# A change to a kernel

A Trainium2 kernel in raw Bass. Each change is traced through the code before it is run; then its result is given, and at the end why.

## The inputs

The reference program's inputs, by name, type and shape:

~~~text
x: float32 [8, 128, 512]
itok_B_2_6: int32 [8]
L0_cond_W_gate: float32 [1376, 512]
L0_cond_W_up: float32 [1376, 512]
L0_cond_W_down: float32 [512, 1376]
L0_cond_A_gate: float32 [1, 16, 16, 512]
L0_cond_B_gate: float32 [1, 16, 1376, 16]
L0_cond_A_up: float32 [1, 16, 16, 512]
L0_cond_B_up: float32 [1, 16, 1376, 16]
L0_cond_A_down: float32 [1, 16, 16, 1376]
L0_cond_B_down: float32 [1, 16, 512, 16]
L0_ffn_ln_w: float32 [512]
L0_ffn_gate_w: float32 [1792, 512]
L0_ffn_up_w: float32 [1792, 512]
L0_ffn_down_w: float32 [512, 1792]
~~~

## The kernel

This version passes the check below.

~~~python
from contextlib import ExitStack
import concourse.bass as bass
from concourse import mybir
TOK, H, R, RANK, B = 1024, 512, 16, 16, 8
P = 128
KT = H // P
FC, FF = 11, 14
NT = FC + FF
PAIRS = B // 2
CH = 512
PT = 2 * P
KS = 96
CR = 1376 - (FC - 1) * P
SHORT = 1
ORDER_B = [ft for ft in range(FC) if ft != SHORT] + [SHORT]
ORDER_E = list(range(FF))
NORM_EPS = 1e-5
LORA_SCALE = 0.5
WARM = 12
B_CUTS = (0, 3 * 2 * P, 5 * 2 * P, FC * 2 * P)
def build(nc, xT_in, x_in, idx_in, wgu_in, wd_in, agu_in, bgu_in, ad_in, bd_in, lnw_in, out):
    f32, f32r, i32 = mybir.dt.float32, mybir.dt.float32r, mybir.dt.int32
    ALU, ACT = mybir.AluOpType, mybir.ActivationFunctionType
    ds = bass.ds
    ctx = ExitStack()
    with ctx:
        def sb(name, shape, dt, where=ctx):
            return where.enter_context(nc.sbuf_tensor(name, shape, dt))
        def sem(name):
            return ctx.enter_context(nc.semaphore(name))
        raw_gu = sb("raw_gu", [P, 2, 2, H], f32)
        raw_d = sb("raw_d", [P, 2, H], f32)
        wgu = sb("wgu", [P, 2, 2, 2, H], f32r)
        xT = sb("xT", [P, 2, KT, TOK], f32r)
        wd = sb("wd", [P, FF * 2 * H], f32r)
        pb = sb("pb", [P, FF * 2 * PT], f32r)
        tok = sb("tok", [P, 4, H], f32)
        silu = sb("silu", [P, 2, CH], f32)
        tadd = sb("tadd", [32, PT], f32)
        tsum = sb("tsum", [32, PT], f32)
        own = sb("own", [P, 4], f32)
        ident = sb("ident", [P, P], f32)
        lnw = sb("lnw", [P, KT], f32)
        stat = sb("stat", [P, 8], f32)
        idx = sb("idx", [1, B], i32)
        with ExitStack() as early:
            act_c = sb("act_c", [P, FC * TOK], f32, early)
            ad = sb("ad", [P, FC, P], f32r, early)
            ad_raw = sb("ad_raw", [P, B, FC * RANK], f32, early)
        act_f = sb("act_f", [P, FF * TOK], f32)
        wd_t = wd[:, :].rearrange("p (t s h) -> p t s h", t=FF, s=2)
        pb_t = pb[:, :].rearrange("p (t s n) -> p t s n", t=FF, s=2)
        wsh = wd[:, 3 * 2 * H:11 * 2 * H].rearrange("p (q g s k m) -> p q g s k m", q=PAIRS, g=2, s=2, k=KT)
        stack = wd[0:KS, 11 * 2 * H:13 * 2 * H].rearrange("p (y q m) -> p y q m", y=2, q=PAIRS)
        bgu = pb[:, 0:4 * FC * P].rearrange("p (s m) -> p s m", s=2)
        tgu01 = wd[0:KS, 13 * 2 * H:14 * 2 * H].rearrange("p (q g n) -> p q g n", q=2, g=2)
        tgu23 = pb[0:KS, 12 * 2 * PT:14 * 2 * PT].rearrange("p (q g n) -> p q g n", q=2, g=2)
        tgu_chunk = (tgu01, tgu23)
        def tgu(q):
            return tgu_chunk[q // 2][:, q % 2]
        def t_rows(chunk, row, g, b):
            return tgu_chunk[chunk][row:row + 32, :, g, b * P:b * P + P]
        ad_hl = ad[:, :, :].rearrange("p t (s b r) -> p t s b r", s=2, b=4)
        agu_raw = act_c[:, 3 * TOK:4 * TOK].rearrange("p (b g k r) -> p b g k r", b=B, g=2, k=KT)
        bgu_raw = act_c[:, 4 * TOK:4 * TOK + 2 * FC * P]
        x_raw = act_c[:, 7 * TOK:11 * TOK].rearrange("p (k n) -> p k n", k=KT)
        bd_raw = raw_gu[CR:P, :, :, :].rearrange("p y g h -> p (y g) h")
        bank = [ctx.enter_context(nc.psum_tensor(f"bank{i}", [P, CH], f32)) for i in range(8)]
        T_BANK = bank[4]
        Y_BANK = [bank[5], bank[7]]
        TR_BANK = bank[6]
        Z_BANK = [bank[4], bank[5]]
        def t_psum(chunk, g, b):
            return bank[4 + 2 * chunk + g][CR:P, :].rearrange("p (q b n) -> p q b n", q=2, b=2)[:, :, b, :]
        s_idx = sem("idx_loaded")
        s_lnw = sem("lnw_loaded")
        s_const = sem("consts_made")
        s_memset = sem("memset_done")
        s_x_ld = [[sem(f"x_loaded_{c}{k}") for k in range(KT if c == 0 else 2)] for c in range(2)]
        s_w0_ld = [sem("gate0_loaded"), sem("up0_loaded")]
        s_w_ld = [sem("w_loaded_even"), sem("w_loaded_odd")]
        s_wd_ld = [sem("wd_loaded_even"), sem("wd_loaded_odd")]
        s_agu_ld, s_bgu_ld = [sem(f"agu_loaded_{q}") for q in range(PAIRS)], [sem("bgu_loaded_0"), sem("bgu_loaded_1")]
        s_ad_ld, s_bd_ld = sem("ad_loaded"), sem("bd_loaded")
        s_st_a, s_st_v = sem("stack_by_scalar"), sem("stack_by_vector")
        s_hi = {n: sem(f"{n}_hi") for n in ("x", "w", "wd", "agu", "bgu", "ad", "bd", "act", "nx", "t")}
        s_split = {n: sem(f"{n}_split") for n in ("x", "w", "wd", "agu", "bgu", "ad", "bd", "act", "nx")}
        s_gate, s_up = sem("gate_ready"), sem("up_ready")
        s_silu, s_act = sem("silu_done"), sem("act_done")
        s_t, s_tadd, s_tsum, s_tsplit = (sem(n) for n in ("t_ready", "tadd_done", "tsum_done", "t_split"))
        s_pb_used = sem("act_pair_used")
        s_y = sem("y_ready")
        s_ss, s_var, s_std, s_inv = (sem(n) for n in ("squares_done", "var_done", "std_done", "inv_done"))
        s_newton = sem("newton_steps")
        s_warm = sem("warm_operand_made")
        s_tcopy = sem("t_copied")
        s_proj0 = sem("tile_0_projected")
        s_kept = [sem("short_chunk_0_kept"), sem("short_chunk_1_kept")]
        s_gsum, s_usum = sem("short_gate_summed"), sem("short_up_summed")
        s_y_taken = sem("y_taken")
        s_tr, s_nraw = sem("transposed"), sem("nraw_done")
        s_xr_ld, s_out = [sem("xrow_loaded_0"), sem("xrow_loaded_1")], [sem("out_stored_0"), sem("out_stored_1")]
        block = ctx.enter_context(nc.Block())
        def v32(ap):
            return ap.bitcast(f32)
        short_raw = raw_gu[:, 1, :, :].rearrange("p g (k m) -> p g k m", k=KT)[:, :, :, 0:CR]
        kept = act_c[0:CR, TOK:3 * TOK].rearrange("p (g n) -> p g n", g=2)
        def a_part(b, part):
            col = CR + RANK * (b % 2)
            return wsh[:, b // 2, :, part, :, col:col + RANK]
        def w_loads(i, c):
            return i + (c + 1) // 2
        def wd_loads(i, c):
            return i + c // 2 + 1
        def over_tiles(eng, first, last, body):
            twos = (last - first + 1) // 2
            if twos > 1:
                with eng.Fori(0, twos) as i:
                    body(i, first)
                    body(i, first + 1)
                first += 2 * twos
            for c in range(first, last + 1):
                body(0, c)
        @block.sync
        def _(sp):
            def load_w(i, c):
                n = 2 * i + c
                if isinstance(n, int) and n == 2:
                    sp.wait_ge(s_split["w"], 2)
                elif not (isinstance(n, int) and n < 2):
                    sp.wait_ge(s_split["w"], 2 * n)
                sp.dma_start(raw_gu[:, c % 2, :, :], wgu_in[ds(n, 1), :, :].rearrange(
                    "o p (g f) -> (o p) g f", g=2)).then_inc(s_w_ld[c % 2], 16)
            def load_wd(i, c):
                n = 2 * i + c
                if not (isinstance(n, int) and n < 2):
                    sp.wait_ge(s_split["wd"], n - 1)
                sp.dma_start(raw_d[:, c % 2, :], wd_in[ds(n, 1), :, :].rearrange(
                    "o p h -> (o p) h")).then_inc(s_wd_ld[c % 2], 16)
            sp.dma_start(idx[:, :], idx_in[:, :]).then_inc(s_idx, 16)
            sp.dma_start(raw_gu[:, 0, 0, :], wgu_in[0, :, 0:H]).then_inc(s_w0_ld[0], 16)
            for k in range(KT):
                sp.dma_start(x_raw[:, k, 0:CH], xT_in[:, k, 0:CH]).then_inc(s_x_ld[0][k], 16)
            sp.dma_start(raw_gu[:, 0, 1, :], wgu_in[0, :, H:2 * H]).then_inc(s_w0_ld[1], 16)
            for k in range(0, KT, 2):
                sp.dma_start(x_raw[:, k:k + 2, CH:TOK], xT_in[:, k:k + 2, CH:TOK]).then_inc(s_x_ld[1][k // 2], 16)
            load_w(0, 1)
            sp.wait_ge(s_idx, 16)
            which = []
            for b in range(B):
                which.append(sp.value_load(idx[0:1, b:b + 1], min_val=0, max_val=R - 1))
                sp.dma_start(agu_raw[:, b], agu_in[ds(which[b], 1)].rearrange(
                    "o p (g k r) -> (o p) g k r", g=2, k=KT)).then_inc(s_agu_ld[b // 2], 16)
            def load_b(part, lo, hi):
                for b in range(B):
                    sp.dma_start(bgu_raw[RANK * b:RANK * b + RANK, lo:hi],
                                 bgu_in[ds(which[b], 1), :, lo:hi].rearrange("o r m -> (o r) m")
                                 ).then_inc(s_bgu_ld[part], 16)
            load_w(0, 2)
            load_b(0, 0, B_CUTS[1])
            load_b(1, B_CUTS[1], B_CUTS[3])
            load_wd(0, 0)
            load_wd(0, 1)
            sp.dma_start(lnw[:, :], lnw_in[:, :]).then_inc(s_lnw, 16)
            def tile_loads(i, c):
                load_w(i, c + 1)
                load_wd(i, c)
            over_tiles(sp, 2, FC - 2, tile_loads)
            load_w(0, FC)
            for b in range(B):
                sp.dma_start(ad_raw[:, b, :], ad_in[ds(which[b], 1)].rearrange("o p f -> (o p) f")
                             ).then_inc(s_ad_ld, 16)
            load_wd(0, FC - 1)
            sp.wait_ge(s_split["w"], 2 * FC + 4)
            for b in range(B):
                row = RANK * (b % 2)
                sp.dma_start(bd_raw[row:row + RANK, b // 2, :],
                             bd_in[ds(which[b], 1)].rearrange("o r h -> (o r) h")).then_inc(s_bd_ld, 16)
            sp.wait_ge(s_split["bd"], 2)
            load_w(0, FC + 1)
            load_wd(0, FC)
            sp.wait_ge(s_split["bd"], PAIRS)
            over_tiles(sp, FC + 1, NT - 2, tile_loads)
            load_wd(0, NT - 1)
            for t in range(2):
                sp.wait_ge(s_y_taken, 8)
                sp.dma_start(tok[:, 2 + t, :], x_in[t * P:t * P + P, :]).then_inc(s_xr_ld[t], 16)
            def store(q, t):
                sp.wait_ge(s_y_taken, 2 * q + t + 9)
                sp.dma_start(out[ds(q * PT + t * P, P), :], tok[:, 2 + t, :]).then_inc(s_out[t], 16)
            with sp.Fori(0, PAIRS - 1) as q:
                for t in range(2):
                    store(q, t)
                    sp.wait_ge(s_out[t], 16 * q + 16)
                    sp.dma_start(tok[:, 2 + t, :], x_in[ds(q * PT + PT + t * P, P), :]).then_inc(s_xr_ld[t], 16)
            for t in range(2):
                store(PAIRS - 1, t)
            for t in range(2):
                sp.wait_ge(s_out[t], 16 * PAIRS)
        @block.gpsimd
        def _(pool):
            nc.gpsimd.memset(ident[:, :], 0.0).then_inc(s_memset, 1)
            nc.gpsimd.memset(own[:, :], LORA_SCALE).then_inc(s_memset, 1)
            nc.gpsimd.memset(v32(ad[:, :, :]), 0.0).then_inc(s_const, 1)
            pool.wait_ge(s_memset, 2)
            nc.gpsimd.affine_select(out=ident[:, :], in_=ident[:, :], compare_op=ALU.not_equal, fill=1.0,
                                    base=0, pattern=[[-1, P]], channel_multiplier=1).then_inc(s_const, 1)
            for col, row in ((0, 0), (2, CR)):
                first, second = own[:, col:col + 1], own[:, col + 1:col + 2]
                nc.gpsimd.affine_select(out=first, in_=first, compare_op=ALU.is_ge, fill=0.0, base=row + RANK - 1,
                                        pattern=[[0, 1]], channel_multiplier=-1).then_inc(s_const, 1)
                nc.gpsimd.affine_select(out=second, in_=second, compare_op=ALU.is_ge, fill=0.0, base=-row - RANK,
                                        pattern=[[0, 1]], channel_multiplier=1).then_inc(s_const, 1)
        @block.scalar
        def _(a):
            def hi(name, out, raw):
                nc.scalar.activation(out, raw, ACT.Copy).then_inc(s_hi[name], 1)
            def hi_x(c):
                for k in range(KT):
                    if c == 0 or k % 2 == 0:
                        a.wait_ge(s_x_ld[c][k // (1 + c)], 16)
                    hi("x", xT[:, 0, k, c * CH:(c + 1) * CH], x_raw[:, k, c * CH:(c + 1) * CH])
            def hi_w(i, c):
                a.wait_ge(s_w_ld[c % 2], 16 * w_loads(i, c))
                if not (isinstance(i, int) and c <= 2):
                    a.wait_ge(s_up, 4 * i + 2 * c - 2)
                for g in range(2):
                    hi("w", wgu[:, c % 2, g, 0, :], raw_gu[:, c % 2, g, :])
            def stack_b(i, c):
                for q in range(PAIRS):
                    ins = nc.scalar.activation(stack[0:32, c % 2, q], v32(bgu[32 * q:32 * q + 32, 0, ds(
                        (2 * i + c) * 2 * P, 2 * P)]), ACT.Copy)
                ins.then_inc(s_st_a, 1)
            def hi_b(part):
                cols = slice(B_CUTS[part], B_CUTS[part + 1])
                if part < 2:
                    a.wait_ge(s_bgu_ld[part], 16 * B)
                hi("bgu", bgu[:, 0, cols], bgu_raw[:, cols])
            def hi_wd(i, c, base, rows=P):
                a.wait_ge(s_wd_ld[c % 2], 16 * wd_loads(i, c))
                hi("wd", wd[0:rows, ds((2 * i + c - base) * 2 * H, H)], raw_d[0:rows, c % 2, :])
            def do_silu(i, c, chunk):
                n = 2 * i + c
                a.wait_ge(s_gate, 2 * n + chunk + 1)
                if not (isinstance(n, int) and n < 1):
                    a.wait_ge(s_act, 2 * n - 2 + chunk + 1)
                nc.scalar.activation(silu[:, chunk, :], bank[2 * chunk][:, :], ACT.Silu).then_inc(s_silu, 1)
            def t_gate_up(chunk):
                for g in range(2):
                    a.wait_ge(s_t, 4 * chunk + g + 3)
                    for b in range(2):
                        ins = nc.scalar.activation(t_rows(chunk, 0, g, b), t_psum(chunk, g, b), ACT.Copy,
                                                   scale=own[CR:P, b + 2:b + 3])
                    ins.then_inc(s_hi["t"], 1)
                a.wait_ge(s_hi["t"], 2 * chunk + 2)
                nc.scalar.activation(tgu_chunk[chunk][32:64], v32(tgu_chunk[chunk][0:32]), ACT.Copy
                                     ).then_inc(s_tcopy, 1)
            def act_pair(q, places, act, before):
                order = ORDER_E if act is act_f else ORDER_B
                for at in places:
                    ft = order[at]
                    if before is not None and at == len(order) - 1:
                        a.wait_ge(s_y, 2 * q + (8 if act is act_f else 0))
                    elif before is not None:
                        a.wait_ge(s_pb_used, before + at + 1)
                    rows = CR if act is act_c and ft == SHORT else P
                    hi("act", pb_t[0:rows, ft, 0, :], act[0:rows, ds(q * PT + ft * TOK, PT)])
            def ad_pair(q):
                for b in range(2):
                    ins = nc.scalar.activation(ad_hl[:, :, 0, b, :], ad_raw[:, ds(2 * q + b, 1), :].rearrange(
                        "p o (t r) -> p (o t) r", r=RANK), ACT.Copy)
                ins.then_inc(s_hi["ad"], 1)
            a.wait_ge(s_warm, 2)
            nc.scalar.activation(stat[:, 1:2], stat[:, 0:1], ACT.Silu).then_inc(s_var, 1)
            a.wait_ge(s_w0_ld[0], 16)
            hi("w", wgu[:, 0, 0, 0, :], raw_gu[:, 0, 0, :])
            hi_x(0)
            a.wait_ge(s_w0_ld[1], 16)
            hi("w", wgu[:, 0, 1, 0, :], raw_gu[:, 0, 1, :])
            hi_x(1)
            def hi_short(q):
                a.wait_ge(s_w_ld[1], 16)
                hi("w", wsh[:, q, :, 0, :, 0:CR], short_raw)
                a.wait_ge(s_agu_ld[q], 32)
                for b in (2 * q, 2 * q + 1):
                    hi("agu", a_part(b, 0), agu_raw[:, b])
            for q in range(PAIRS):
                hi_short(q)
            a.wait_ge(s_proj0, 1)
            hi_w(0, 2)
            def short_silu(chunk):
                a.wait_ge(s_gsum, chunk + 1)
                a.wait_ge(s_act, chunk + 1)
                nc.scalar.activation(silu[0:CR, chunk, :], kept[:, 0, chunk * CH:chunk * CH + CH], ACT.Silu
                                     ).then_inc(s_silu, 1)
            hi_b(0)
            a.wait_ge(s_hi["bgu"], 1)
            stack_b(0, 0)
            a.wait_ge(s_const, 6)
            t_gate_up(0)
            stack_b(0, 1)
            do_silu(0, 0, 0)
            hi_wd(0, 0, 0)
            hi_wd(0, 1, 0, CR)
            t_gate_up(1)
            for g in range(2):
                ins = nc.scalar.activation(kept[:, g, CH:TOK], bank[6 + g][0:CR, :], ACT.Copy)
            ins.then_inc(s_kept[1], 1)
            a.wait_ge(s_up, 2)
            stack_b(0, 2)
            do_silu(0, 0, 1)
            hi_b(1)
            short_silu(0)
            short_silu(1)
            def tile(i, c, base):
                hi_w(i, c + 1)
                if base == 0:
                    stack_b(i, c + 1)
                hi_wd(i, c, base)
                do_silu(i, c, 0)
                do_silu(i, c, 1)
            a.wait_ge(s_hi["bgu"], 2)
            tile(0, 2, 0)
            hi_b(2)
            a.wait_ge(s_hi["bgu"], 3)
            over_tiles(a, 3, FC - 2, lambda i, c: tile(i, c, 0))
            hi_w(0, FC)
            hi_wd(0, FC - 1, 0)
            do_silu(0, FC - 1, 0)
            a.wait_ge(s_st_a, FC)
            a.wait_ge(s_st_v, FC)
            a.wait_ge(s_ad_ld, 16 * B)
            ad_pair(0)
            a.wait_ge(s_act, 2 * FC - 1)
            act_pair(0, range(FC), act_c, None)
            do_silu(0, FC - 1, 1)
            a.wait_ge(s_bd_ld, 16 * B)
            def norm(q, t):
                m = 2 * q + t
                a.wait_ge(s_y, m + 1)
                nc.scalar.activation(silu[:, 0, :], Y_BANK[t][:, :], ACT.Square,
                                     accum_out=stat[:, 0:1]).then_inc(s_ss, 1)
                a.wait_ge(s_var, m + 2)
                nc.scalar.activation(stat[:, 2:3], stat[:, 1:2], ACT.Sqrt).then_inc(s_std, 1)
            def hi_nx(q, t):
                m = 2 * q + t
                a.wait_ge(s_nraw, m + 1)
                hi("nx", xT[:, 0, :, ds(m * P, P)], silu[:, 1, :].rearrange("p (k n) -> p k n", k=KT))
            def pair_b(q, last):
                a.wait_ge(s_t, 2 * PAIRS + q + 1)
                nc.scalar.activation(tadd[:, :], T_BANK[64:96, 0:PT], ACT.Copy).then_inc(s_tadd, 1)
                hi("bd", wd_t[CR:P, SHORT, 0, :], bd_raw[:, ds(q, 1), :].rearrange("p o h -> p (o h)"))
                a.wait_ge(s_tsum, q + 1)
                for b in range(2):
                    half = slice(b * P, b * P + P)
                    ins = nc.scalar.activation(pb_t[CR:P, SHORT, 0, half], tsum[:, half], ACT.Copy,
                                               scale=own[0:32, b:b + 1])
                ins.then_inc(s_hi["t"], 1)
                if not last:
                    ad_pair(q + 1)
                    act_pair(q + 1, range(0, 4), act_c, q * (FC - 1))
                norm(q, 0)
                if not last:
                    act_pair(q + 1, range(4, FC), act_c, q * (FC - 1))
                norm(q, 1)
                hi_nx(q, 0)
                hi_nx(q, 1)
            with a.Fori(0, PAIRS - 1) as q:
                pair_b(q, False)
            pair_b(PAIRS - 1, True)
            do_silu(0, FC, 0)
            hi_w(0, FC + 1)
            hi_wd(0, FC, FC)
            do_silu(0, FC, 1)
            over_tiles(a, FC + 1, NT - 2, lambda i, c: tile(i, c, FC))
            hi_wd(0, NT - 1, FC)
            do_silu(0, NT - 1, 0)
            a.wait_ge(s_act, 2 * NT - 1)
            act_pair(0, range(FF), act_f, None)
            do_silu(0, NT - 1, 1)
            a.wait_ge(s_act, 2 * NT)
            with a.Fori(1, PAIRS) as q:
                act_pair(q, range(FF), act_f, PAIRS * (FC - 1) + (q - 1) * (FF - 1))
        @block.vector
        def _(v):
            def sub(out, raw, part):
                return nc.vector.tensor_tensor(out, raw, v32(part), ALU.subtract)
            def lo(name, count, out, raw, part):
                v.wait_ge(s_hi[name], count)
                sub(out, raw, part).then_inc(s_split[name], 1)
            def lo_x(c):
                for k in range(KT):
                    cols = slice(c * CH, (c + 1) * CH)
                    lo("x", KT * c + k + 1, xT[:, 1, k, cols], x_raw[:, k, cols], xT[:, 0, k, cols])
            def lo_w(i, c, g):
                count = 4 * i + 2 * c + g + (1 if isinstance(i, int) and c == 0 else 3)
                lo("w", count, wgu[:, c % 2, g, 1, :], raw_gu[:, c % 2, g, :],
                   wgu[:, c % 2, g, 0, :])
            def stack_b(i, c):
                if not (isinstance(i, int) and c < 2):
                    v.wait_ge(s_up, 4 * i + 2 * c - 2)
                for row, part in ((32, 1), (64, 0)):
                    for q in range(PAIRS):
                        ins = nc.vector.tensor_copy(stack[row:row + 32, c % 2, q], v32(bgu[
                            32 * q:32 * q + 32, part, ds((2 * i + c) * 2 * P, 2 * P)]))
                ins.then_inc(s_st_v, 1)
            def lo_b(part):
                cols = slice(B_CUTS[part], B_CUTS[part + 1])
                lo("bgu", part + 1, bgu[:, 1, cols], bgu_raw[:, cols], bgu[:, 0, cols])
            def lo_wd(i, c, base, rows=P):
                n = 2 * i + c
                at = (n - base) * 2 * H
                lo("wd", n + 1, wd[0:rows, ds(at + H, H)], raw_d[0:rows, c % 2, :], wd[0:rows, ds(at, H)])
            def do_act(i, c, chunk, act, base):
                n = 2 * i + c
                v.wait_ge(s_up, 2 * n + chunk + 1)
                v.wait_ge(s_silu, 2 * n + chunk + 1)
                nc.vector.tensor_tensor(act[:, ds((n - base) * TOK + chunk * CH, CH)], silu[:, chunk, :],
                                        bank[2 * chunk + 1][:, :], ALU.mult).then_inc(s_act, 1)
            def act_pair(q, places, act, count):
                order = ORDER_E if act is act_f else ORDER_B
                for at in places:
                    ft = order[at]
                    rows = CR if act is act_c and ft == SHORT else P
                    lo("act", count + at + 1, pb_t[0:rows, ft, 1, :], act[0:rows, ds(q * PT + ft * TOK, PT)],
                       pb_t[0:rows, ft, 0, :])
            def ad_pair(q):
                v.wait_ge(s_hi["ad"], q + 1)
                for b in range(2):
                    ins = sub(ad_hl[:, :, 1, b, :], ad_raw[:, ds(2 * q + b, 1), :].rearrange(
                        "p o (t r) -> p (o t) r", r=RANK), ad_hl[:, :, 0, b, :])
                ins.then_inc(s_split["ad"], 1)
            nc.vector.memset(v32(pb[:, 0:P]), 0.0).then_inc(s_warm, 1)
            nc.vector.memset(stat[:, :], 0.0).then_inc(s_warm, 1)
            lo_w(0, 0, 0)
            lo_x(0)
            lo_w(0, 0, 1)
            lo_x(1)
            def lo_short(q):
                lo("w", 3 + q, wsh[:, q, :, 1, :, 0:CR], short_raw, wsh[:, q, :, 0, :, 0:CR])
                for b in (2 * q, 2 * q + 1):
                    lo("agu", b + 1, a_part(b, 1), agu_raw[:, b], a_part(b, 0))
            def t_gate_up(chunk):
                for g in range(2):
                    v.wait_ge(s_hi["t"], 2 * chunk + g + 1)
                    for b in range(2):
                        ins = nc.vector.scalar_tensor_tensor(
                            t_rows(chunk, 64, g, b), t_psum(chunk, g, b), own[CR:P, b + 2:b + 3],
                            v32(t_rows(chunk, 0, g, b)), ALU.mult, ALU.subtract)
                ins.then_inc(s_tsplit, 1)
            def short_sums(chunk):
                cols = slice(chunk * CH, chunk * CH + CH)
                for g, ready, done in ((0, s_gate, s_gsum), (1, s_up, s_usum)):
                    v.wait_ge(ready, chunk + 3)
                    nc.vector.tensor_tensor(kept[:, g, cols], kept[:, g, cols], bank[4 + 2 * chunk + g][0:CR, :],
                                            ALU.add).then_inc(done, 1)
            def short_act(chunk):
                v.wait_ge(s_silu, chunk + 3)
                v.wait_ge(s_usum, chunk + 1)
                nc.vector.tensor_tensor(act_c[0:CR, TOK + chunk * CH:TOK + chunk * CH + CH], silu[0:CR, chunk, :],
                                        kept[:, 1, chunk * CH:chunk * CH + CH], ALU.mult).then_inc(s_act, 1)
            for q in range(PAIRS):
                lo_short(q)
            lo_w(0, 2, 0)
            lo_w(0, 2, 1)
            lo_b(0)
            v.wait_ge(s_split["bgu"], 1)
            stack_b(0, 0)
            v.wait_ge(s_const, 6)
            t_gate_up(0)
            stack_b(0, 1)
            for g in range(2):
                ins = nc.vector.tensor_copy(kept[:, g, 0:CH], bank[4 + g][0:CR, :])
            ins.then_inc(s_kept[0], 1)
            do_act(0, 0, 0, act_c, 0)
            t_gate_up(1)
            lo_wd(0, 0, 0)
            lo_wd(0, 1, 0, CR)
            stack_b(0, 2)
            do_act(0, 0, 1, act_c, 0)
            short_sums(0)
            short_sums(1)
            short_act(0)
            short_act(1)
            def tile(i, c, act, base):
                lo_w(i, c + 1, 0)
                lo_w(i, c + 1, 1)
                if base == 0:
                    stack_b(i, c + 1)
                lo_wd(i, c, base)
                do_act(i, c, 0, act, base)
                do_act(i, c, 1, act, base)
            lo_w(0, 3, 0)
            lo_w(0, 3, 1)
            lo_b(1)
            v.wait_ge(s_split["bgu"], 2)
            stack_b(0, 3)
            lo_wd(0, 2, 0)
            do_act(0, 2, 0, act_c, 0)
            do_act(0, 2, 1, act_c, 0)
            lo_b(2)
            v.wait_ge(s_split["bgu"], 3)
            over_tiles(v, 3, FC - 2, lambda i, c: tile(i, c, act_c, 0))
            lo_w(0, FC, 0)
            lo_w(0, FC, 1)
            lo_wd(0, FC - 1, 0)
            do_act(0, FC - 1, 0, act_c, 0)
            ad_pair(0)
            act_pair(0, range(FC), act_c, 0)
            do_act(0, FC - 1, 1, act_c, 0)
            v.wait_ge(s_lnw, 16)
            def norm(q, t):
                m = 2 * q + t
                v.wait_ge(s_ss, m + 1)
                nc.vector.tensor_scalar(stat[:, 1:2], stat[:, 0:1], 1.0 / H, NORM_EPS, ALU.mult, ALU.add
                                        ).then_inc(s_var, 1)
                v.wait_ge(s_std, m + 1)
                nc.vector.reciprocal(stat[:, 3:4], stat[:, 2:3]).then_inc(s_inv, 1)
                v.wait_ge(s_inv, m + 1)
                steps = [
                    lambda: nc.vector.tensor_scalar(stat[:, 4:5], stat[:, 3:4], stat[:, 3:4], stat[:, 1:2],
                                                    ALU.mult, ALU.mult),
                    lambda: nc.vector.tensor_scalar(stat[:, 5:6], stat[:, 4:5], -0.5, 1.5, ALU.mult, ALU.add),
                    lambda: nc.vector.tensor_tensor(stat[:, 6:7], stat[:, 3:4], stat[:, 5:6], ALU.mult),
                ]
                for k, step in enumerate(steps):
                    step().then_inc(s_newton, 1)
                    v.wait_ge(s_newton, 3 * m + k + 1)
                nc.vector.tensor_scalar(tok[:, t, :], Y_BANK[t][:, :], stat[:, 6:7], None, ALU.mult
                                        ).then_inc(s_y_taken, 1)
            def lo_nx(q, t):
                m = 2 * q + t
                raw = silu[:, 1, :].rearrange("p (k n) -> p k n", k=KT)
                v.wait_ge(s_tr, m + 1)
                if t == 1:
                    v.wait_ge(s_split["nx"], m)
                nc.vector.tensor_tensor(raw, TR_BANK[:, :].rearrange("p (k n) -> p k n", k=KT),
                                        lnw[:, :].unsqueeze(2).to_broadcast([P, KT, P]), ALU.mult
                                        ).then_inc(s_nraw, 1)
                lo("nx", m + 1, xT[:, 1, :, ds(m * P, P)], raw, xT[:, 0, :, ds(m * P, P)])
            def pair_b(q, last):
                v.wait_ge(s_tadd, q + 1)
                nc.vector.tensor_tensor(tsum[:, :], T_BANK[0:32, 0:PT], tadd[:, :], ALU.add).then_inc(s_tsum, 1)
                lo("bd", q + 1, wd_t[CR:P, SHORT, 1, :], bd_raw[:, ds(q, 1), :].rearrange("p o h -> p (o h)"),
                   wd_t[CR:P, SHORT, 0, :])
                v.wait_ge(s_hi["t"], q + 5)
                v.wait_ge(s_tsum, q + 1)
                for b in range(2):
                    half = slice(b * P, b * P + P)
                    ins = nc.vector.scalar_tensor_tensor(pb_t[CR:P, SHORT, 1, half], tsum[:, half], own[0:32, b:b + 1],
                                                         v32(pb_t[CR:P, SHORT, 0, half]), ALU.mult, ALU.subtract)
                ins.then_inc(s_tsplit, 1)
                if not last:
                    ad_pair(q + 1)
                    act_pair(q + 1, range(0, 4), act_c, (q + 1) * FC)
                norm(q, 0)
                if not last:
                    act_pair(q + 1, range(4, FC), act_c, (q + 1) * FC)
                norm(q, 1)
                lo_nx(q, 0)
                lo_nx(q, 1)
            with v.Fori(0, PAIRS - 1) as q:
                pair_b(q, False)
            pair_b(PAIRS - 1, True)
            do_act(0, FC, 0, act_f, FC)
            lo_w(0, FC + 1, 0)
            lo_w(0, FC + 1, 1)
            lo_wd(0, FC, FC)
            do_act(0, FC, 1, act_f, FC)
            over_tiles(v, FC + 1, NT - 2, lambda i, c: tile(i, c, act_f, FC))
            lo_wd(0, NT - 1, FC)
            do_act(0, NT - 1, 0, act_f, FC)
            act_pair(0, range(FF), act_f, PAIRS * FC)
            do_act(0, NT - 1, 1, act_f, FC)
            def add_x(q, t):
                v.wait_ge(s_xr_ld[t], 16 * q + 16)
                v.wait_ge(s_y, 2 * q + t + 9)
                nc.vector.tensor_tensor(tok[:, 2 + t, :], tok[:, 2 + t, :], Z_BANK[t][:, :], ALU.add
                                        ).then_inc(s_y_taken, 1)
            with v.Fori(0, PAIRS - 1) as q:
                add_x(q, 0)
                act_pair(q + 1, range(FF), act_f, PAIRS * FC + (q + 1) * FF)
                add_x(q, 1)
            add_x(PAIRS - 1, 0)
            add_x(PAIRS - 1, 1)
        @block.tensor
        def _(pe):
            mm = nc.tensor.matmul
            PASSES = ((0, 0), (0, 1), (1, 0))
            def project(par, g, chunk, lora, first=None, cols=(0, CH)):
                lo, hi = cols
                for k in range(KT):
                    if first is not None:
                        pe.wait_ge(s_split["x"], first + k)
                    for s, r in PASSES:
                        last = k == KT - 1 and s == 1 and not lora
                        ins = mm(bank[2 * chunk + g][:, lo:hi], wgu[:, par, g, s, k * P:(k + 1) * P],
                                 xT[:, r, k, chunk * CH + lo:chunk * CH + hi],
                                 start=(k == 0 and s == 0 and r == 0), stop=last)
                return ins
            def lora_gu(par, g, chunk, z, alone):
                for q in (2 * chunk, 2 * chunk + 1):
                    half = (q % 2) * PT
                    ins = mm(z[:, half:half + PT], stack[:, par, q, g * P:(g + 1) * P], tgu(q)[:, g, :],
                             start=(alone and q % 2 == 0), stop=(q % 2 == 1))
                ins.then_inc((s_gate, s_up)[g], 1)
            def short_tile(q, g):
                z = bank[4 + q // 2 * 2 + g]
                for k in range(KT):
                    for s, r in PASSES:
                        ins = mm(z[:, q % 2 * PT:q % 2 * PT + PT], wsh[:, q, g, s, k, :],
                                 xT[:, r, k, q * PT:(q + 1) * PT],
                                 start=(q % 2 == 0 and k == 0 and s == 0 and r == 0),
                                 stop=(q % 2 == 1 and k == KT - 1 and s == 1))
                ins.then_inc(s_t, 1)
            pe.wait_ge(s_warm, 1)
            for _ in range(WARM):
                mm(bank[3][:, :].rearrange("p (k n) -> p k n", k=KT), pb[:, 0:P],
                   pb[:, 0:P].unsqueeze(1).to_broadcast([P, KT, P]), start=True, stop=True)
            pe.wait_ge(s_split["w"], 1)
            project(0, 0, 0, True, first=1)
            pe.wait_ge(s_split["w"], 2)
            project(0, 1, 0, True)
            project(0, 0, 1, True, first=KT + 1)
            project(0, 1, 1, True).then_inc(s_proj0, 1)
            def lora_tile_0(chunk):
                pe.wait_ge(s_tsplit, chunk + 1)
                pe.wait_ge(s_tcopy, chunk + 1)
                for g in range(2):
                    lora_gu(0, g, chunk, bank[2 * chunk + g], False)
            def lora_short():
                pe.wait_ge(s_st_a, 2)
                pe.wait_ge(s_st_v, 2)
                for chunk in range(2):
                    pe.wait_ge(s_kept[chunk], 1)
                    for g in range(2):
                        lora_gu(1, g, chunk, bank[4 + 2 * chunk + g], True)
            for q in range(PAIRS):
                pe.wait_ge(s_split["w"], 3 + q)
                pe.wait_ge(s_split["agu"], 2 * q + 2)
                short_tile(q, 0)
                if q == PAIRS - 1:
                    pe.wait_ge(s_st_a, 1)
                    pe.wait_ge(s_st_v, 1)
                    lora_tile_0(0)
                short_tile(q, 1)
            pe.wait_ge(s_split["w"], 7)
            pe.wait_ge(s_silu, 1)
            project(0, 0, 0, True)
            lora_tile_0(1)
            lora_short()
            pe.wait_ge(s_split["w"], 8)
            pe.wait_ge(s_act, 1)
            project(0, 1, 0, True)
            pe.wait_ge(s_st_a, 3)
            pe.wait_ge(s_st_v, 3)
            for g in range(2):
                lora_gu(0, g, 0, bank[g], False)
            for g in range(2):
                pe.wait_ge((s_silu, s_act)[g], 2)
                project(0, g, 1, True)
                lora_gu(0, g, 1, bank[2 + g], False)
            def tile(i, c, lora):
                n = 2 * i + c
                for chunk in range(2):
                    for g in range(2):
                        if chunk == 0:
                            pe.wait_ge(s_split["w"], 2 * n + g + 3)
                        pe.wait_ge((s_silu, s_act)[g], 2 * n - 2 + chunk + 1)
                        ins = project(c % 2, g, chunk, lora)
                        if lora:
                            if chunk == 0 and g == 0:
                                pe.wait_ge(s_st_a, n + 1)
                                pe.wait_ge(s_st_v, n + 1)
                            lora_gu(c % 2, g, chunk, bank[2 * chunk + g], False)
                        else:
                            ins.then_inc((s_gate, s_up)[g], 1)
            over_tiles(pe, 3, FC - 1, lambda i, c: tile(i, c, True))
            def down(z, ft, t, last):
                for s, r in PASSES:
                    ins = mm(z[:, :], pb_t[:, ft, s, t * P:(t + 1) * P], wd_t[:, ft, r, :],
                             start=(ft == 0 and s == 0 and r == 0), stop=(ft == last and s == 1))
                return ins
            def transposes(q, t):
                pe.wait_ge(s_y_taken, 2 * q + t + 1)
                if t == 1:
                    pe.wait_ge(s_nraw, 2 * q + 1)
                for k in range(KT):
                    ins = nc.tensor.transpose(TR_BANK[:, k * P:(k + 1) * P], tok[:, t, k * P:(k + 1) * P],
                                              ident[:, :])
                ins.then_inc(s_tr, 1)
            T_AHEAD = 4
            def t_down(q, at):
                ft = ORDER_B[at]
                rows = CR if ft == SHORT else P
                pe.wait_ge(s_split["act"], q * FC + at + 1)
                for r in range(2):
                    ins = mm(T_BANK[:, 0:PT], ad[0:rows, ft, :], pb_t[0:rows, ft, r, :],
                             start=(at == 0 and r == 0), stop=(ft == SHORT and r == 1))
                return ins
            def pair_b(q, first):
                pe.wait_ge(s_split["ad"], q + 1)
                for at in range(T_AHEAD):
                    t_down(q, at)
                if not first:
                    pe.wait_ge(s_y_taken, 2 * q - 1)
                for at, ft in enumerate(ORDER_B[:-1]):
                    if at >= T_AHEAD:
                        t_down(q, at)
                    down(Y_BANK[0], ft, 0, SHORT)
                    if at in (2, 7) and not first:
                        transposes(q - 1, int(at == 7))
                t_down(q, FC - 1).then_inc(s_t, 1)
                for at, ft in enumerate(ORDER_B[:-1]):
                    down(Y_BANK[1], ft, 1, SHORT).then_inc(s_pb_used, 1)
                    if at == 4:
                        pe.wait_ge(s_split["bd"], q + 1)
                        pe.wait_ge(s_tsplit, q + 3)
                        down(Y_BANK[0], SHORT, 0, SHORT).then_inc(s_y, 1)
                down(Y_BANK[1], SHORT, 1, SHORT).then_inc(s_y, 1)
            pe.wait_ge(s_split["wd"], FC)
            pe.wait_ge(s_const, 6)
            pair_b(0, True)
            with pe.Fori(1, PAIRS) as q:
                pair_b(q, False)
            pe.wait_ge(s_split["nx"], 4)
            for g in range(2):
                pe.wait_ge(s_split["w"], 2 * FC + g + 3)
                project(FC % 2, g, 0, False).then_inc((s_gate, s_up)[g], 1)
                transposes(PAIRS - 1, g)
            pe.wait_ge(s_split["nx"], 6)
            for g in range(2):
                project(FC % 2, g, 1, False, cols=(0, PT))
            pe.wait_ge(s_split["nx"], 8)
            for g in range(2):
                project(FC % 2, g, 1, False, cols=(PT, CH)).then_inc((s_gate, s_up)[g], 1)
            over_tiles(pe, FC + 1, NT - 1, lambda i, c: tile(i, c, False))
            pe.wait_ge(s_split["wd"], NT)
            with pe.Fori(0, PAIRS) as q:
                for t in range(2):
                    pe.wait_ge(s_y_taken, 2 * q + t + 7)
                    for ft in range(FF):
                        if t == 0:
                            pe.wait_ge(s_split["act"], PAIRS * FC + q * FF + ft + 1)
                        ins = down(Z_BANK[t], ft, t, FF - 1)
                        if ft == FF - 1:
                            ins.then_inc(s_y, 1)
                        elif t == 1:
                            ins.then_inc(s_pb_used, 1)
def kernel(**inputs):
    import numpy as np
    import concourse.bacc as bacc
    from concourse.bass_utils import run_bass_kernel_spmd
    def arr(name):
        return np.asarray(inputs[name])
    def pad_rows(w, rows):
        return np.concatenate([w, np.zeros((rows - w.shape[0],) + w.shape[1:], w.dtype)], 0)
    order = [0, FC - 1] + list(range(1, FC - 1))
    def gate_up(gate, up, tiles):
        both = np.stack([pad_rows(gate, tiles * P), pad_rows(up, tiles * P)])
        return both.reshape(2, tiles, P, KT, P).transpose(1, 4, 0, 3, 2).reshape(tiles, P, 2 * H)
    def down(w, tiles):
        return pad_rows(w.T, tiles * P).reshape(tiles, P, H)
    x = arr("x").reshape(TOK, H)
    a_gu = np.stack([arr("L0_cond_A_gate")[0], arr("L0_cond_A_up")[0]])
    b_gu = np.stack([arr("L0_cond_B_gate")[0], arr("L0_cond_B_up")[0]])
    b_gu = np.concatenate([b_gu, np.zeros((2, R, FC * P - b_gu.shape[2], RANK), b_gu.dtype)], 2)
    a_d = arr("L0_cond_A_down")[0]
    a_d = np.concatenate([a_d, np.zeros((R, RANK, FC * P - a_d.shape[2]), a_d.dtype)], 2)
    feeds = {
        "xT_in": x.T.reshape(KT, P, TOK).transpose(1, 0, 2),
        "x_in": x,
        "idx_in": arr("itok_B_2_6").reshape(1, B),
        "wgu_in": np.concatenate([gate_up(arr("L0_cond_W_gate"), arr("L0_cond_W_up"), FC)[order],
                                  gate_up(arr("L0_ffn_gate_w"), arr("L0_ffn_up_w"), FF)], 0),
        "wd_in": np.concatenate([down(arr("L0_cond_W_down"), FC)[order], down(arr("L0_ffn_down_w"), FF)], 0),
        "agu_in": a_gu.reshape(2, R, RANK, KT, P).transpose(1, 4, 0, 3, 2).reshape(R, P, 2 * KT * RANK),
        "bgu_in": b_gu.reshape(2, R, FC, P, RANK)[:, :, order].transpose(1, 4, 2, 0, 3).reshape(R, RANK, 2 * FC * P),
        "ad_in": a_d.reshape(R, RANK, FC, P)[:, :, order].transpose(0, 3, 2, 1).reshape(R, P, FC * RANK),
        "bd_in": arr("L0_cond_B_down")[0].transpose(0, 2, 1),
        "lnw_in": arr("L0_ffn_ln_w").reshape(KT, P).T,
    }
    feeds = {k: np.ascontiguousarray(v) for k, v in feeds.items()}
    nc = bacc.Bacc("TRN2", target_bir_lowering=False, num_devices=1, dynamic_dma_scratch_size=1024)
    args = [nc.dram_tensor(k, v.shape, mybir.dt.from_np(v.dtype), kind="ExternalInput").ap()
            for k, v in feeds.items()]
    out = nc.dram_tensor("out", (TOK, H), mybir.dt.float32, kind="ExternalOutput").ap()
    build(nc, *args, out)
    r = run_bass_kernel_spmd(nc, [feeds], core_ids=[0])
    return r.results[0]["out"].reshape(B, P, H)
~~~

## The check

Each version is built for the chip and then run in the instruction-level simulator with its race detector on. The run must end, and the outputs must be finite and agree with the reference within bounds. A version can fail by a data race, a semaphore race, a deadlock, NaN or inf, wrong values, a read of memory that it has not written, or a refusal by the build. The simulator fills memory that was never written with NaN and refuses most reads of bytes that still belong to an earlier tile.

## Change 1, to the kernel above

~~~diff
--- before.py
+++ after.py
@@ -16,7 +16,7 @@
 ORDER_E = list(range(FF))
 NORM_EPS = 1e-5
 LORA_SCALE = 0.5
-WARM = 12
+WARM = 11
 B_CUTS = (0, 3 * 2 * P, 5 * 2 * P, FC * 2 * P)
 def build(nc, xT_in, x_in, idx_in, wgu_in, wd_in, agu_in, bgu_in, ad_in, bd_in, lnw_in, out):
     f32, f32r, i32 = mybir.dt.float32, mybir.dt.float32r, mybir.dt.int32
@@ -101,6 +101,7 @@
         s_tr, s_nraw = sem("transposed"), sem("nraw_done")
         s_xr_ld, s_out = [sem("xrow_loaded_0"), sem("xrow_loaded_1")], [sem("out_stored_0"), sem("out_stored_1")]
         block = ctx.enter_context(nc.Block())
+        HALVES = (slice(0, H // 2), slice(H // 2, H))
         def v32(ap):
             return ap.bitcast(f32)
         short_raw = raw_gu[:, 1, :, :].rearrange("p g (k m) -> p g k m", k=KT)[:, :, :, 0:CR]
@@ -193,10 +194,12 @@
                     store(q, t)
                     sp.wait_ge(s_out[t], 16 * q + 16)
                     sp.dma_start(tok[:, 2 + t, :], x_in[ds(q * PT + PT + t * P, P), :]).then_inc(s_xr_ld[t], 16)
+            store(PAIRS - 1, 0)
+            for h, cols in enumerate(HALVES):
+                sp.wait_ge(s_y_taken, 4 * PAIRS + h)
+                sp.dma_start(out[TOK - P:TOK, cols], tok[:, 3, cols]).then_inc(s_out[1], 16)
             for t in range(2):
-                store(PAIRS - 1, t)
-            for t in range(2):
-                sp.wait_ge(s_out[t], 16 * PAIRS)
+                sp.wait_ge(s_out[t], 16 * (PAIRS + t))
         @block.gpsimd
         def _(pool):
             nc.gpsimd.memset(ident[:, :], 0.0).then_inc(s_memset, 1)
@@ -582,7 +585,11 @@
                 act_pair(q + 1, range(FF), act_f, PAIRS * FC + (q + 1) * FF)
                 add_x(q, 1)
             add_x(PAIRS - 1, 0)
-            add_x(PAIRS - 1, 1)
+            v.wait_ge(s_xr_ld[1], 16 * PAIRS)
+            for h, cols in enumerate(HALVES):
+                v.wait_ge(s_y, 4 * PAIRS + h)
+                nc.vector.tensor_tensor(tok[:, 3, cols], tok[:, 3, cols], Z_BANK[1][:, cols], ALU.add
+                                        ).then_inc(s_y_taken, 1)
         @block.tensor
         def _(pe):
             mm = nc.tensor.matmul
@@ -676,9 +683,9 @@
                         else:
                             ins.then_inc((s_gate, s_up)[g], 1)
             over_tiles(pe, 3, FC - 1, lambda i, c: tile(i, c, True))
-            def down(z, ft, t, last):
+            def down(z, ft, t, last, cols=slice(0, H)):
                 for s, r in PASSES:
-                    ins = mm(z[:, :], pb_t[:, ft, s, t * P:(t + 1) * P], wd_t[:, ft, r, :],
+                    ins = mm(z[:, cols], pb_t[:, ft, s, t * P:(t + 1) * P], wd_t[:, ft, r, cols],
                              start=(ft == 0 and s == 0 and r == 0), stop=(ft == last and s == 1))
                 return ins
             def transposes(q, t):
@@ -736,17 +743,25 @@
                 project(FC % 2, g, 1, False, cols=(PT, CH)).then_inc((s_gate, s_up)[g], 1)
             over_tiles(pe, FC + 1, NT - 1, lambda i, c: tile(i, c, False))
             pe.wait_ge(s_split["wd"], NT)
-            with pe.Fori(0, PAIRS) as q:
-                for t in range(2):
-                    pe.wait_ge(s_y_taken, 2 * q + t + 7)
-                    for ft in range(FF):
-                        if t == 0:
-                            pe.wait_ge(s_split["act"], PAIRS * FC + q * FF + ft + 1)
-                        ins = down(Z_BANK[t], ft, t, FF - 1)
-                        if ft == FF - 1:
-                            ins.then_inc(s_y, 1)
-                        elif t == 1:
-                            ins.then_inc(s_pb_used, 1)
+            def rows_e(q, t):
+                pe.wait_ge(s_y_taken, 2 * q + t + 7)
+                for ft in range(FF):
+                    if t == 0:
+                        pe.wait_ge(s_split["act"], PAIRS * FC + q * FF + ft + 1)
+                    ins = down(Z_BANK[t], ft, t, FF - 1)
+                    if ft == FF - 1:
+                        ins.then_inc(s_y, 1)
+                    elif t == 1:
+                        ins.then_inc(s_pb_used, 1)
+            with pe.Fori(0, PAIRS - 1) as q:
+                rows_e(q, 0)
+                rows_e(q, 1)
+            rows_e(PAIRS - 1, 0)
+            pe.wait_ge(s_y_taken, 2 * PAIRS + 6)
+            for cols in HALVES:
+                for ft in range(FF):
+                    ins = down(Z_BANK[1], ft, 1, FF - 1, cols)
+                ins.then_inc(s_y, 1)
 def kernel(**inputs):
     import numpy as np
     import concourse.bacc as bacc
~~~

### Trace

1. The hunks, in order.
   - `WARM` goes from 12 to 11: warm-up matmuls into `bank[3]`.
   - `HALVES` is new: column slices 0:256 and 256:512.
   - Sync tail: the last row tile is stored in two DMAs from `tok[:, 3, cols]`. They wait on `s_y_taken` and increment `s_out[1]`. The final waits become `16 * (PAIRS + t)`.
   - Vector tail: `add_x(PAIRS - 1, 1)` becomes two half-width adds that read `Z_BANK[1][:, cols]` and wait on `s_y`.
   - `down` gains `cols`, default 0:512.
   - Tensor tail: the `Fori` runs over 3 pairs, then `rows_e(3, 0)`, then two half-width accumulation groups into `Z_BANK[1]`, which is `bank[5]`, each ending in an increment of `s_y`.

2. `WARM`. The 11 matmuls read `pb[:, 0:P]`, behind `pe.wait_ge(s_warm, 1)`. The first `s_warm` increment is carried by the vector memset of those bytes. No wait counts warm matmuls, and `bank[3]` gets `start` again in `project(0, 1, 1, True)`. This hunk is harmless.

3. Does the unrolled tensor loop keep its counts? `s_y` is 8 after the B phase (4 pairs × 2). `rows_e` for q=0..2 adds 6, giving 14, and `rows_e(3, 0)` gives 15. Half 0 gives 16 and half 1 gives 17. The vector waits `s_y >= 4 * PAIRS + h`, which is 16 and then 17. The scalar's largest `s_y` wait is `2 * q + 8` at q=3, that is 14. All can be met, each by the intended increment.

4. `s_pb_used`. The B phase gives 4 × 10 = 40. Phase E, t=1, q=0..2 gives 3 × 13 = 39, so 79. The scalar's largest wait is `before + at + 1` at q=3, at=12: 40 + 26 + 13 = 79. The increments dropped in the last t=1 tile were never waited for.

5. `s_split["act"]`. `rows_e(3, 0)` waits up to 44 + 42 + 14 = 100, and the vector increments 44 + 56 = 100 times. The half groups have no such wait, but they follow `rows_e(3, 0)` on the same queue, whose sequencer has already met 100. Every `pb_t` tile of pair 3 is thus split. `wd_t` is covered by `pe.wait_ge(s_split["wd"], NT)`.

6. May the first half overwrite an unread `bank[5]`? `pe.wait_ge(s_y_taken, 2 * PAIRS + 6)` is 14. `s_y_taken` is 8 after the norms; the adds (0,0) through (2,1) bring it to 14. The fourteenth is the add that read `bank[5]` for q=2, so the bank is free when half 0 begins. The old expression 2·3+1+7 is also 14.

7. Accumulation bits. In each half `start` is true once, at ft=0, s=0, r=0. The Trainium skill's PSUM page says that `first_mm` clears the bits of the whole 2 KiB bank in the quadrants written, and leaves the data. When half 1 starts, half 0 already has its last matmul (`stop` at ft=13, s=1), so it accumulates no more. Half 1 has clear bits on 256:512, overwrites once, then adds 41 times. The values come out right as far as accumulation goes.

8. Sync stores. `s_y_taken` goes 15 at `add_x(3, 0)`, 16 at half 0, 17 at half 1. `store(3, 0)` waits 2·3+0+9 = 15; the half stores wait 16 and 17. The first store reads columns 0:256 of `tok[:, 3]` while the vector writes 256:512: disjoint bytes. The `out` columns are disjoint too.

9. Do two DMAs in flight on `s_out[1]` make an ambiguous wait? After three loop stores it is 48, and `sp.wait_ge(s_out[1], 16 * q + 16)` has consumed each. The two halves add 32, making 80. The only later wait is 16·(4+1) = 80, the full total, which no partial set can reach. `s_out[0]` ends at 64 and is waited at 64. No semaphore race here.

10. Vector operands. `v.wait_ge(s_xr_ld[1], 64)`: one load before the loop plus three inside make 64. Each add has one PSUM input and one SBUF input, f32, 256 columns against 256, and writes SBUF: legal. Matmul output of 256 columns fits within one bank. `HALVES` is defined in `build` before all the blocks that use it.

11. Now the overlap in time on `bank[5]`. The last matmul of half 0 carries `s_y` → 16. The tensor queue next issues half 1 with no wait: `for cols in HALVES: for ft in range(FF): down(Z_BANK[1], ft, 1, FF - 1, cols)`, 42 matmuls writing `bank[5][:, 256:512]` on all 128 partitions. At the same 16 the vector passes `v.wait_ge(s_y, 4 * PAIRS + h)` with h=0 and reads `Z_BANK[1][:, 0:256]`, also `bank[5]`, all 128 partitions.

12. Does any line order these two? The tensor waits for nothing after `s_y_taken >= 14`; the vector's first half add would raise it to 16, and the tensor never looks. The vector does not wait for 17 before its first read. Could the vector be late by itself? Before that read it has only `add_x(3, 0)`, released at `s_y` = 15, 42 half-width matmuls earlier, and the residual row load, requested after the q=2 store. Nothing keeps that read beyond the end of half 1, and ordinarily it falls inside it.

13. Do disjoint columns save it? The Trainium skill's PSUM page states that a TensorE write and a VectorE read in the same bank and 32-partition quadrant at once raise the collision error even on disjoint columns, and that guarding must go by bank × quadrant. Both accesses span all four quadrants. Elsewhere the kernel respects this: `Z_BANK[0]` and `Z_BANK[1]` alternate, transposes for t=1 wait on `s_nraw`, and where scalar copies `bank[6 + g][0:CR, :]` beside the vector's reads of rows `CR:P`, the rows split at 96, a quadrant edge.

14. Weighing. Counts, values, operands, stores and termination all hold. One fault stands: the vector's half-0 read of `bank[5]` against the tensor's half-1 writes to the same bank and quadrants, unordered in both directions. No byte is shared, so a purely byte-wise comparison would not show it; a bank-level check would. The forecast is a race reported as a PSUM bank conflict at the end of the run.

Verdict before the run: it fails with a data race (chance of passing: 14 in 100).

### Result

The version failed with a data race.

~~~text
PsumBankConflict: PSUM bank conflict (core 0): DVE READ(bank5) and the earlier PE WRITE(bank5) both use PSUM bank 5, partitions 0-31, and nothing orders them: the earlier instruction is PE instruction #2110 and engine DVE is only synchronized with PE instructions through #2091.
Prior Instruction I-3578 :  PE Matmult out=[dt.float32@bank5_set+256:[[512, 128], [1, 256]]] in=[dt.float32r@wd_set+6400:[[14336, 128], [1, 256]], dt.float32r@pb_set+3200:[[7168, 128], [1, 128]]] start_tensor_calc=False stop_tensor_calc=False tile_size=(128, 128) tile_position=(0, 0) 
Current Instruction I-2344 : DVE TensorTensor wait:S[y_ready]>=16 out=[dt.float32@tok_set+1536:[[2048, 128], [1, 256]]] in=[dt.float32@tok_set+1536:[[2048, 128], [1, 256]], dt.float32@bank5_set:[[512, 128], [1, 256]]] op=AluOpType.add  update:S[y_taken]++1
~~~

## Trying a fix

Step 11 found this. PE #2110 writes `bank5_set+256`; `wd_set+6400` and `pb_set+3200` place it at ft=6, first pass, of half 1. It is 19 past #2091, the half-0 matmul behind `S[y_ready]>=16`. The halves need separate banks; a wait would lose their overlap.

~~~diff
--- before.py
+++ after.py
@@ -103,4 +103,5 @@
         block = ctx.enter_context(nc.Block())
         HALVES = (slice(0, H // 2), slice(H // 2, H))
+        HALF_BANK = (Z_BANK[1], TR_BANK)
         def v32(ap):
             return ap.bitcast(f32)
@@ -589,5 +590,5 @@
             for h, cols in enumerate(HALVES):
                 v.wait_ge(s_y, 4 * PAIRS + h)
-                nc.vector.tensor_tensor(tok[:, 3, cols], tok[:, 3, cols], Z_BANK[1][:, cols], ALU.add
+                nc.vector.tensor_tensor(tok[:, 3, cols], tok[:, 3, cols], HALF_BANK[h][:, cols], ALU.add
                                         ).then_inc(s_y_taken, 1)
         @block.tensor
@@ -759,7 +760,7 @@
             rows_e(PAIRS - 1, 0)
             pe.wait_ge(s_y_taken, 2 * PAIRS + 6)
-            for cols in HALVES:
+            for h, cols in enumerate(HALVES):
                 for ft in range(FF):
-                    ins = down(Z_BANK[1], ft, 1, FF - 1, cols)
+                    ins = down(HALF_BANK[h], ft, 1, FF - 1, cols)
                 ins.then_inc(s_y, 1)
 def kernel(**inputs):
~~~

Half 1 now fills `bank[6]` while the vector reads `bank[5]`; its own read waits for `s_y` at 17. `TR_BANK` was last read for the norm in `lo_nx(3, 1)`, and the tensor queue has waited for `s_split["nx"]` at 8 since. Counts and columns stay, and each group starts in its own bank. The remaining risk is a hidden complaint about the two stores sharing `s_out[1]`, but the only later wait asks for the full 80. Chance of passing: 92 in 100.

The patched version passed the check.

The pass confirms that splitting the halves between `bank[5]` and `bank[6]` removes the reported conflict and that the shared `s_out[1]` raises no complaint; it was not run on a chip. The patch cures the fault and adds no wait. It gives up neither the half-width stores nor the overlap, and takes only a bank that is idle by then. The printed code shows no other place to mend. The `WARM` hunk was not tested alone.

## Why change 1 failed

The rule that decides is on the Trainium skill's PSUM page: accesses by two engines must be ordered by bank × quadrant, not by address. Before the change, the last tile was one group in `bank[5]`, read after its final `s_y` increment, with no matmul behind it. The page measures this pairing on trn2 as `PSUM_COLLISION`, status 1004, with mostly wrong read data. A chip would be harmed when the accesses overlap (this kernel on a chip: not run).

The trace in hindsight. The trace's forecast was right, and steps 11 to 13 decided it. Recounted, `s_y` 15, 16, 17, `s_pb_used` 79, `s_split["act"]` 100, `s_y_taken` 14 and `s_out[1]` 80 all hold. The result settles the doubt left in step 14: the check compares banks. The patched version keeps the same semaphore totals, halves and stores, and its simulator pass agrees with steps 3 to 5 and 8 to 10. It also agrees with step 6, since half 0 still goes to `bank[5]` behind the wait for 14. Step 7 concerns halves that share one bank, which the patched version no longer has, so the pass does not test that part.

To carry over. When one PSUM accumulation is split into column parts so that another engine drains the first while TensorE fills the second, check that the parts lie in different banks or that the drain and the next writes are ordered; disjoint columns of one bank are not enough for any two of TensorE, VectorE and ScalarE that touch the same 32-partition quadrant.
